# A change to a kernel

A Trainium2 kernel in raw Bass. Each change is traced through the code before it is run; then its result is given, and at the end why.

## The inputs

From the reference program:

~~~python
kernel_name = 'mk_adj_preln_d4_adj_r2_e1b605'
~~~

The reference program's inputs, by name, type and shape:

~~~text
x: float32 [128, 128, 128]
adj: float32 [128, 128]
L0_gnn_Wg0: float32 [128, 128]
L0_gnn_bg0: float32 [128]
L0_gnn_Wg1: float32 [128, 128]
L0_gnn_bg1: float32 [128]
L0_gnn_Wih: float32 [4, 512, 128]
L0_gnn_Whh: float32 [4, 512, 128]
L0_gnn_bih: float32 [4, 512]
L0_gnn_bhh: float32 [4, 512]
L1_gnn_Wqkv: float32 [128, 384]
L1_gnn_Wo: float32 [128, 128]
L2_gnn_W: float32 [3, 128, 128]
L2_gnn_bias: float32 [128]
L3_gnn_W_lin: float32 [128, 128]
L3_gnn_W_val: float32 [128, 128]
L3_gnn_a: float32 [4, 32]
L3_gnn_W_out: float32 [128, 128]
L3_gnn_src: int32 [256]
L3_gnn_dst: int32 [256]
~~~

## The kernel

This version passes the check below. Parts that the changes do not touch are left out, as marked.

~~~python
from contextlib import ExitStack
import concourse.bass as bass
from concourse import mybir
F32 = mybir.dt.float32
F32R = mybir.dt.float32r
I32 = mybir.dt.int32
ALU = mybir.AluOpType
ACT = mybir.ActivationFunctionType
AXX = mybir.AxisListType.X
P = 128
EPS = 1e-5
LOG_EPS = 1e-8
NEG = -1e30
CUT = -3e38
SLOPE = 0.2
I, F, G, O = range(4)
def sync_names(nc, ctx, names):
    return {n: ctx.enter_context(nc.semaphore(n)) for n in names.split()}
def four_layers(nc, x_in, adj, adjT, Wg0, bg0, Wg1, bg1, WihT, WhhT, bihT, bhhT, WqkvT, Wo, W2, bias2,
                WlvT, a_col, WoutT, src_row, src_col, dst_row, dst_col, out):
    B = x_in.shape[0]
    T = C = P
    SKIPS = WihT.shape[1] // (4 * P)
    HEADS = a_col.shape[1]
    DH = C // HEADS
    E = src_row.shape[1]
    EC = E // P
    NB = 16
    TURNS = B // NB
    with ExitStack() as ctx:
        def sb(name, shape, dt=F32):
            return ctx.enter_context(nc.sbuf_tensor(name, shape, dt))
        passed = ctx.enter_context(nc.semaphore("passed"))
        def wait_apart(eng, sem, value):
            eng.wait_ge(sem, value)
            eng.sem_inc(passed, 1)
        def scope():
            stack = ctx.enter_context(ExitStack())
            return stack, lambda name, shape, dt=F32: stack.enter_context(nc.sbuf_tensor(name, shape, dt))
        x = sb("x", [P, B, C])
        ps = ctx.enter_context(nc.psum_tensor("ps", [P, 8, 512], F32))
        ident = sb("ident", [P, P])
# ... lines 43 to 54 left out
        w_lv = sb("w_lv", [P, 2, P])
        w_out = sb("w_out", [P, P])
        a_blk = sb("a_blk", [P, HEADS])
        iota_p = sb("iota_p", [P, EC])
        hot_s = sb("hot_s", [P, E])
        hot_d = sb("hot_d", [P, E])
        hot_sd = sb("hot_sd", [P, E])
        hot_sT = sb("hot_sT", [P, EC, P])
        hot_dT = sb("hot_dT", [P, EC, P])
        same = sb("same", [P, EC, E])
        cut_f = sb("cut_f", [P, E])
        cut_b = sb("cut_b", [P, E])
        log_a = sb("log_a", [P, EC])
        half = sb("half", [P, NB])
        stats = sb("stats", [P, NB, 6])
        mv = sb("mv", [P, NB, 2])
        rstd = sb("rstd", [P, NB])
        hn = sb("hn", [P, NB, C])
# ... lines 73 to 75 left out
        part, tmp = scope()
# ... lines 77 to 98 left out
        S = sync_names(nc, ctx, "ld_x0 ld_x ld_w made pool_link dve_link act_link pe_link")
        with nc.Block() as block:
            @block.sync
            def _(sp):
                sp.dma_start(x[:, 0:NB, :], x_in[0:NB].rearrange("b t c -> t b c")).then_inc(S["ld_x0"], 16)
                for dst, s in ((w_g[:, 0], Wg0), (w_g[:, 1], Wg1), (w_raw[:, 0], WihT),
                               (w_raw[:, 1], WhhT), (b_ih[:], bihT), (b_hh[:], bhhT),
# ... lines 106 to 120 left out
            def _(pool):
                n = [0]
                def link(ins):
                    n[0] += 1
                    ins.then_inc(S["pool_link"], 1)
                    pool.wait_ge(S["pool_link"], n[0])
# ... lines 127 to 146 left out
                link(nc.gpsimd.affine_select(out=a_blk[:], in_=a_blk[:], compare_op=ALU.is_ge, fill=0.0,
                                             base=DH - 1, pattern=[[DH, HEADS]], channel_multiplier=-1))
                nc.gpsimd.memset(log_a[:], 0.0).then_inc(S["made"], 1)
            @block.vector
            def _(dve):
                n = [0]
                def link(ins):
                    n[0] += 1
                    ins.then_inc(S["dve_link"], 1)
                    dve.wait_ge(S["dve_link"], n[0])
# ... lines 157 to 185 left out
                link(nc.vector.tensor_tensor(hot_sd[:], hot_s[:], hot_d[:], ALU.add))
# ... lines 187 to 199 left out
                link(nc.vector.tensor_reduce(rank[:], picked[:], AXX, ALU.add))
                nc.vector.tensor_scalar(rank[:], rank[:], LOG_EPS, None, ALU.add).then_inc(S["made"], 1)
            @block.scalar
            def _(act):
                act.wait_ge(S["made"], 4)
                nc.scalar.activation(log_a[:], rank[:], ACT.Ln).then_inc(S["act_link"], 1)
            @block.tensor
            def _(pe):
# ... lines 208 to 225 left out
        part.close()
        def norm_stats(b0, k, n, done, slot=0):
            for j in range(k, k + n):
                nc.vector.bn_stats(stats[:, slot + j],
                                   x[:, bass.ds(b0 + j, 1), :].rearrange("p a c -> p (a c)")).then_inc(done, 1)
        def norm_aggr(k, n, done):
            for j in range(k, k + n):
                nc.vector.bn_aggr(mv[:, j], stats[:, j]).then_inc(done, 1)
        def norm_apply(b0, k, n, done, slot=0):
            for j in range(k, k + n):
                nc.vector.tensor_scalar(hn[:, slot + j], x[:, bass.ds(b0 + j, 1), :].rearrange("p a c -> p (a c)"),
                                        mv[:, slot + j, 0:1], rstd[:, slot + j:slot + j + 1], ALU.subtract,
                                        ALU.mult).then_inc(done, 1)
        GB = NB // 2
        CH = GB * T // 512
        CB = 512 // T
        hT = tmp0("hT", [P, 2, GB, T])
        u = tmp0("u", [P, 2, GB, C])
        H = tmp0("H", [P, 2, GB, T])
# ... lines 245 to 257 left out
        NS = len(steps)
# ... lines 259 to 261 left out
        TG, TP = gates_before[NS], parts_before[NS]
        TRANSPOSE, U0, A0, U1, A1, STEP = range(6)
        OUT = STEP + NS
        ITEMS = OUT + 1
        BEHIND = 1
        def interleave(engine, item):
            def turn(i, first, last):
                for n in range(ITEMS):
                    item(i, 0, n, not last, not first)
                    if n >= BEHIND:
                        item(i, 1, n - BEHIND, not last, not first)
                    elif not first:
                        item(i - 1, 1, n - BEHIND + ITEMS, True, True)
# ... lines 275 to 280 left out
        def at(buf, p, j, b0, nb, w):
            return buf[:, b0:b0 + nb, j:j + p * (w - 1) + 1:p]
        inner = [not st[2] for st in steps[:-1]]
        def lo_sem(g, k):
            return sa(g, "a_lo" if inner[k] else "a_lo_end")
        def lo_count(i, k):
            kinds = [z == inner[k] for z in inner]
            return i * sum(kinds) + sum(kinds[:k + 1])
        def flat(buf, nb, w):
            return buf[:, 0:nb * w].rearrange("p (b w) -> p b w", b=nb)
# ... lines 291 to 296 left out
        A = [sync_names(nc, ctx, " ".join(f"{n}{g}" for n in
# ... lines 298 to 300 left out
        def sa(g, name):
            return A[g][f"{name}{g}"]
# ... lines 303 to 504 left out
        part, tmp = scope()
        W1 = 4
        QB = NB // W1
# ... lines 508 to 515 left out
        S = sync_names(nc, ctx, "b_stats b_aggr b_var b_rstd b_aff b_hn b_hTp b_hT b_qp b_q b_sp b_s b_max b_e b_pTp "
                                "b_pT b_yp b_y b_op b_inv b_o")
        def bank(g, k):
            return ps[:, 2 * g + k]
        def by4(ap, n=QB):
            return ap.rearrange("p (b t) -> p b t", b=n)
        with nc.Block() as block:
            @block.gpsimd
            def _(pool):
                with pool.Fori(0, TURNS) as i:
                    wait_apart(pool, S["b_aggr"], i * NB + NB)
                    nc.gpsimd.tensor_scalar(rstd[:], mv[:, :, 1], EPS, None, ALU.add).then_inc(S["b_var"], 1)
                    pool.wait_ge(S["b_var"], i + 1)
                    nc.gpsimd.tensor_tensor(rstd[:], rstd[:], half[:], ALU.pow).then_inc(S["b_rstd"], 1)
                    for g in range(W1):
                        wait_apart(pool, S["b_aff"], i * NB + (g + 1) * QB)
                        nc.gpsimd.tensor_scalar(hn[:, g * QB:(g + 1) * QB], hn[:, g * QB:(g + 1) * QB], 0.0, None,
                                                ALU.max).then_inc(S["b_hn"], 1)
            @block.vector
            def _(dve):
                def norm(i, g):
                    norm_stats(i * NB, g * QB, QB, S["b_stats"])
                    wait_apart(dve, S["b_stats"], i * NB + (g + 1) * QB)
                    norm_aggr(g * QB, QB, S["b_aggr"])
# ... lines 540 to 634 left out
        part, tmp = scope()
# ... lines 636 to 638 left out
        S = sync_names(nc, ctx, "c_stats c_aggr c_var c_rstd c_aff c_hn c_xb c_zp c_z0 c_z12 c_op c_o")
        with nc.Block() as block:
            @block.gpsimd
            def _(pool):
                def turn(i, first):
                    wait_apart(pool, S["c_aggr"], i * NB + NB)
                    nc.gpsimd.tensor_scalar(rstd[:], mv[:, :, 1], EPS, None, ALU.add).then_inc(S["c_var"], 1)
                    pool.wait_ge(S["c_var"], i + 1)
                    nc.gpsimd.tensor_tensor(rstd[:], rstd[:], half[:], ALU.pow).then_inc(S["c_rstd"], 1)
                    for g in range(W1):
                        wait_apart(pool, S["c_aff"], i * NB + (g + 1) * QB)
                        nc.gpsimd.tensor_scalar(hn[:, g * QB:(g + 1) * QB], hn[:, g * QB:(g + 1) * QB], 0.0, None,
                                                ALU.max).then_inc(S["c_hn"], 1)
                    for g in range(W1):
                        if not first:
                            pool.wait_ge(S["c_o"], i * W1 - W1 + g + 1)
                        nc.gpsimd.tensor_tensor(xb[:, g * QB:(g + 1) * QB], x[:, bass.ds(i * NB + g * QB, QB), :],
                                                bias2_bc[:].unsqueeze(1).to_broadcast([P, QB, C]),
                                                ALU.add).then_inc(S["c_xb"], 1)
                turn(0, True)
                with pool.Fori(1, TURNS) as i:
                    turn(i, False)
# ... lines 661 to 690 left out
            @block.scalar
            def _(act):
                with act.Fori(0, TURNS) as i:
                    for g in range(W1):
                        act.wait_ge(S["c_zp"], i * W1 + g + 1)
                        nc.scalar.activation(z12[:, g].rearrange("p b k t -> p (b k t)").rearrange(
                            "p (a n) -> p a n", a=2), ps[:, 4 * (g % 2) + 1:4 * (g % 2) + 3],
                                             ACT.Copy).then_inc(S["c_z12"], 1)
            @block.tensor
            def _(pe):
                def turn(i, first):
                    for h in range(2):
                        for g in (2 * h, 2 * h + 1):
# ... lines 704 to 731 left out
        part, tmp = scope()
        SB = P // HEADS
        SUPER = B // SB
        NG = SB // QB
        xq = tmp("xq", [P, 2, QB, C])
        xv = tmp("xv", [P, SB, C])
        rl = tmp("rl", [P, 2, 2, 512])
        lr = tmp("lr", [P, 2, QB, E])
        hT3 = tmp("hT3", [P, 2, QB, T])
        lg = tmp("lg", [P, EC, P])
        lgT = tmp("lgT", [P, E])
        fwd = tmp("fwd", [P, E])
        bwd = tmp("bwd", [P, E])
        expT = tmp("expT", [P, E])
        ex = tmp("ex", [P, EC, P])
        att = tmp("att", [P, EC, P])
        va = tmp("va", [P, 2, EC, QB, C])
        y3 = tmp("y3", [P, 2, QB, T])
        S = sync_names(nc, ctx, "d_stats d_aggr d_var d_rstd d_aff d_hn d_hTp d_hT d_xp d_xq d_xv d_zp d_rl d_lr d_lgp d_lg "
                                "d_lgTp d_lgT d_fb d_m d_sub d_exp d_exTp d_ex d_denp d_att d_vp d_va d_yp d_y "
                                "d_op d_o d_st")
        LGB = 7
        with nc.Block() as block:
            @block.gpsimd
            def _(pool):
                with pool.Fori(0, B // NB) as i:
                    wait_apart(pool, S["d_aggr"], i * NB + NB)
                    nc.gpsimd.tensor_scalar(rstd[:], mv[:, :, 1], EPS, None, ALU.add).then_inc(S["d_var"], 1)
                    pool.wait_ge(S["d_var"], i + 1)
                    nc.gpsimd.tensor_tensor(rstd[:], rstd[:], half[:], ALU.pow).then_inc(S["d_rstd"], 1)
            @block.sync
            def _(sp):
                with sp.Fori(0, B // QB) as i:
                    sp.wait_ge(S["d_o"], i + 1)
                    sp.dma_start(out[bass.ds(i * QB, QB)].rearrange("b t c -> t b c"),
                                 x[:, bass.ds(i * QB, QB), :]).then_inc(S["d_st"], 16)
                sp.wait_ge(S["d_st"], 16 * (B // QB))
            @block.vector
            def _(dve):
                with dve.Fori(0, SUPER) as s:
                    for n in range(0, NG, 2):
                        if n % 4 == 0:
                            i = s * (SB // NB) + n // 4
                            norm_stats(i * NB, 0, NB, S["d_stats"])
                            wait_apart(dve, S["d_stats"], i * NB + NB)
                            norm_aggr(0, NB, S["d_aggr"])
                            dve.wait_ge(S["d_rstd"], i + 1)
                            norm_apply(i * NB, 0, NB, S["d_hn"])
                        for g in range(2):
                            dve.wait_ge(S["d_xp"], s * NG + n + g + 1)
                            nc.vector.tensor_copy(xv[:, (n + g) * QB:(n + g + 1) * QB],
                                                  by4(ps[:, 3 * g + 2])).then_inc(S["d_xv"], 1)
                        for g in range(2):
                            for k in range(2):
                                dve.wait_ge(S["d_rl"], (s * NG + n + g) * 2 + k + 1)
                                nc.vector.scalar_tensor_tensor(
                                    lr[:, g, 2 * k:2 * k + 2].rearrange("p b e -> p (b e)"), ps[:, 3 * g + k], SLOPE,
                                    rl[:, g, k], ALU.mult, ALU.add).then_inc(S["d_lr"], 1)
                    dve.wait_ge(S["d_lgp"], s * NG + NG)
                    for c in range(EC):
                        nc.vector.tensor_scalar(lg[:, c], ps[:, LGB, c * P:(c + 1) * P], log_a[:, c:c + 1], None,
                                                ALU.add).then_inc(S["d_lg"], 1)
                    dve.wait_ge(S["d_lgTp"], s + 1)
                    nc.vector.tensor_copy(lgT[:], ps[:, 0, 0:E]).then_inc(S["d_lgT"], 1)
                    dve.wait_ge(S["d_lgT"], s + 1)
                    nc.vector.tensor_tensor_scan(fwd[:], cut_f[:], lgT[:], 0.0, ALU.add, ALU.max).then_inc(S["d_fb"], 1)
                    nc.vector.tensor_tensor_scan(bwd[:, ::-1], cut_b[:, ::-1], lgT[:, ::-1], 0.0, ALU.add,
                                                 ALU.max).then_inc(S["d_fb"], 1)
                    dve.wait_ge(S["d_fb"], 2 * s + 2)
                    nc.vector.tensor_tensor(fwd[:], fwd[:], bwd[:], ALU.max).then_inc(S["d_m"], 1)
                    dve.wait_ge(S["d_m"], s + 1)
                    nc.vector.tensor_tensor(bwd[:], lgT[:], fwd[:], ALU.subtract).then_inc(S["d_sub"], 1)
                    dve.wait_ge(S["d_exTp"], s + 1)
                    nc.vector.tensor_copy(ex[:].rearrange("p c n -> p (c n)"), ps[:, 1, 0:E]).then_inc(S["d_ex"], 1)
                    dve.wait_ge(S["d_denp"], s + 1)
                    nc.vector.reciprocal(att[:].rearrange("p c n -> p (c n)"), ps[:, 2, 0:E]).then_inc(S["d_ex"], 1)
                    dve.wait_ge(S["d_ex"], 2 * s + 2)
                    nc.vector.tensor_tensor(att[:], att[:], ex[:], ALU.mult).then_inc(S["d_att"], 1)
                    dve.wait_ge(S["d_att"], s + 1)
                    for n in range(NG):
                        g = n % 2
                        for c in range(EC):
                            dve.wait_ge(S["d_vp"], (s * NG + n) * EC + c + 1)
                            nc.vector.tensor_tensor(
                                va[:, g, c].rearrange("p b (h d) -> p (b h) d", h=HEADS),
                                ps[:, 3 * g + c].rearrange("p (n d) -> p n d", d=DH),
                                att[:, c, n * QB * HEADS:(n + 1) * QB * HEADS].unsqueeze(2).to_broadcast(
                                    [P, QB * HEADS, DH]), ALU.mult).then_inc(S["d_va"], 1)
                        if n > 0:
                            m = n - 1
                            dve.wait_ge(S["d_op"], s * NG + m + 1)
                            xs = x[:, bass.ds(s * SB + m * QB, QB), :]
                            nc.vector.tensor_tensor(xs, xs, by4(ps[:, 3 * (m % 2) + 2]), ALU.add).then_inc(S["d_o"], 1)
                    dve.wait_ge(S["d_op"], s * NG + NG)
                    xs = x[:, bass.ds(s * SB + (NG - 1) * QB, QB), :]
                    nc.vector.tensor_tensor(xs, xs, by4(ps[:, 3 * ((NG - 1) % 2) + 2]), ALU.add).then_inc(S["d_o"], 1)
            @block.scalar
            def _(act):
                with act.Fori(0, SUPER) as s:
                    for n in range(0, NG, 2):
                        for g in range(2):
                            act.wait_ge(S["d_hTp"], s * NG + n + g + 1)
                            nc.scalar.activation(hT3[:, g], by4(ps[:, 3 * g]), ACT.Relu).then_inc(S["d_hT"], 1)
                        for g in range(2):
                            act.wait_ge(S["d_xp"], s * NG + n + g + 1)
                            nc.scalar.activation(xq[:, g], by4(ps[:, 3 * g + 1]), ACT.Copy).then_inc(S["d_xq"], 1)
                        for g in range(2):
                            for k in range(2):
                                act.wait_ge(S["d_zp"], (s * NG + n + g) * 2 + k + 1)
                                nc.scalar.activation(rl[:, g, k], ps[:, 3 * g + k], ACT.Relu,
                                                     scale=1.0 - SLOPE).then_inc(S["d_rl"], 1)
                    act.wait_ge(S["d_sub"], s + 1)
                    nc.scalar.activation(expT[:], bwd[:], ACT.Exp).then_inc(S["d_exp"], 1)
                    for n in range(NG):
                        g = n % 2
                        act.wait_ge(S["d_yp"], s * NG + n + 1)
                        nc.scalar.activation(y3[:, g], by4(ps[:, 6]), ACT.Copy).then_inc(S["d_y"], 1)
            @block.tensor
            def _(pe):
                def turn(s, first):
                    for h in range(NG // 2):
                        ns = (2 * h, 2 * h + 1)
                        for n in ns:
                            g = n % 2
                            if h > 0:
                                pe.wait_ge(S["d_lr"], (s * NG + n - 1) * 2)
                            elif not first:
                                pe.wait_ge(S["d_o"], s * NG - 2 + g + 1)
                            pe.wait_ge(S["d_hn"], (s * NG + n + 1) * QB)
                            for b in range(QB):
                                ins = nc.tensor.transpose(ps[:, 3 * g, b * T:(b + 1) * T], hn[:, (n % 4) * QB + b],
                                                          ident[:])
                            ins.then_inc(S["d_hTp"], 1)
                        for n in ns:
                            g = n % 2
                            pe.wait_ge(S["d_hT"], s * NG + n + 1)
                            for k in range(2):
                                for b in range(QB):
                                    ins = nc.tensor.matmul(ps[:, 3 * g + 1 + k, b * C:(b + 1) * C], hT3[:, g, b],
                                                           w_lv[:, k], start=True, stop=True)
                            ins.then_inc(S["d_xp"], 1)
                        for n in ns:
                            g = n % 2
                            pe.wait_ge(S["d_xq"], s * NG + n + 1)
                            pe.wait_ge(S["d_xv"], s * NG + n + 1)
                            for k in range(2):
                                for b in range(2):
                                    ins = nc.tensor.matmul(ps[:, 3 * g + k, b * E:(b + 1) * E], xq[:, g, 2 * k + b],
                                                           hot_sd[:], start=True, stop=True)
                                ins.then_inc(S["d_zp"], 1)
                        for n in ns:
                            g = n % 2
                            pe.wait_ge(S["d_lr"], (s * NG + n + 1) * 2)
                            for b in range(QB):
                                for c in range(EC):
                                    col = c * P + (n * QB + b) * HEADS
                                    ins = nc.tensor.matmul(ps[:, LGB, col:col + HEADS],
                                                           lr[:, g, b, c * P:(c + 1) * P], a_blk[:],
                                                           start=True, stop=True)
                            ins.then_inc(S["d_lgp"], 1)
                    pe.wait_ge(S["d_lg"], s * EC + EC)
                    for c in range(EC):
                        ins = nc.tensor.transpose(ps[:, 0, c * P:(c + 1) * P], lg[:, c], ident[:])
                    ins.then_inc(S["d_lgTp"], 1)
                    pe.wait_ge(S["d_exp"], s + 1)
                    for c in range(EC):
                        ins = nc.tensor.transpose(ps[:, 1, c * P:(c + 1) * P], expT[:, c * P:(c + 1) * P], ident[:])
                    ins.then_inc(S["d_exTp"], 1)
                    pe.wait_ge(S["d_ex"], 2 * s + 1)
                    for c in range(EC):
                        for k in range(EC):
                            ins = nc.tensor.matmul(ps[:, 2, c * P:(c + 1) * P], same[:, k, c * P:(c + 1) * P], ex[:, k],
                                                   start=(k == 0), stop=(k == EC - 1))
                    ins.then_inc(S["d_denp"], 1)
                    pe.wait_ge(S["d_att"], s + 1)
                    for n in range(NG + 1):
                        if n < NG:
                            g = n % 2
                            if n >= 2:
                                pe.wait_ge(S["d_va"], (s * NG + n - 1) * EC)
                            for c in range(EC):
                                nc.tensor.matmul(ps[:, 3 * g + c], hot_d[:, c * P:(c + 1) * P],
                                                 xv[:, n * QB:(n + 1) * QB].rearrange("p b c -> p (b c)"),
                                                 start=True, stop=True).then_inc(S["d_vp"], 1)
                        if n > 0:
                            m = n - 1
                            g = m % 2
                            pe.wait_ge(S["d_va"], (s * NG + m + 1) * EC)
                            if m > 0:
                                pe.wait_ge(S["d_y"], s * NG + m)
                            for b in range(QB):
                                for c in range(EC):
                                    ins = nc.tensor.matmul(ps[:, 6, b * T:(b + 1) * T], va[:, g, c, b], hot_sT[:, c],
                                                           start=(c == 0), stop=(c == EC - 1))
                            ins.then_inc(S["d_yp"], 1)
                            pe.wait_ge(S["d_y"], s * NG + m + 1)
                            if m >= 2:
                                pe.wait_ge(S["d_o"], s * NG + m - 1)
                            for b in range(QB):
                                ins = nc.tensor.matmul(ps[:, 3 * g + 2, b * C:(b + 1) * C], y3[:, g, b], w_out[:],
                                                       start=True, stop=True)
                            ins.then_inc(S["d_op"], 1)
                turn(0, True)
                with pe.Fori(1, SUPER) as s:
                    turn(s, False)
def kernel(x, adj, L0_gnn_Wg0, L0_gnn_bg0, L0_gnn_Wg1, L0_gnn_bg1, L0_gnn_Wih, L0_gnn_Whh, L0_gnn_bih, L0_gnn_bhh,
# ... lines 938 to 942 left out
    def lay(a):
        return np.ascontiguousarray(a)
# ... lines 945 to 962 left out
    for name, a in laid.items():
        a = lay(a)
        arrays[f"in_{name}"] = a
        args[name] = nc.dram_tensor(f"in_{name}", a.shape, mybir.dt.from_np(a.dtype), kind="ExternalInput").ap()
    out = nc.dram_tensor("out", x.shape, F32, kind="ExternalOutput").ap()
# ... lines 968 to 970 left out
~~~

## The check

Each version is built for the chip and then run in the instruction-level simulator with its race detector on. The run must end, and the outputs must be finite and agree with the reference within bounds. A version can fail by a data race, a semaphore race, a deadlock, NaN or inf, wrong values, a read of memory that it has not written, or a refusal by the build. The simulator fills memory that was never written with NaN and refuses most reads of bytes that still belong to an earlier tile.

## Change 1, to the kernel above

~~~diff
--- before.py
+++ after.py
@@ -57,8 +57,8 @@
         a_blk = sb("a_blk", [P, HEADS])
         iota_p = sb("iota_p", [P, EC])
         hot_s = sb("hot_s", [P, E])
-        hot_d = sb("hot_d", [P, E])
-        hot_sd = sb("hot_sd", [P, E])
+        hot_d = sb("hot_d", [P, E], F32R)
+        hot_sd = sb("hot_sd", [P, E], F32R)
         hot_sT = sb("hot_sT", [P, EC, P])
         hot_dT = sb("hot_dT", [P, EC, P])
         same = sb("same", [P, EC, E])
@@ -183,7 +183,7 @@
                 link(nc.vector.tensor_copy(w_vo[:], ps[:, 3, P:2 * P]))
                 link(nc.vector.tensor_scalar(hot_s[:], srt[:, 0], iota_p[:, 0:1], None, ALU.is_equal))
                 link(nc.vector.tensor_scalar(hot_d[:], srt[:, 1], iota_p[:, 0:1], None, ALU.is_equal))
-                link(nc.vector.tensor_tensor(hot_sd[:], hot_s[:], hot_d[:], ALU.add))
+                link(nc.vector.tensor_tensor(hot_sd[:], hot_s[:], hot_d[:].bitcast(F32), ALU.add))
                 nc.vector.memset(is_less[:], 0.0).then_inc(S["made"], 1)
                 for c in range(EC):
                     link(nc.vector.tensor_scalar(hot_sT[:, c], iota_e[:, 0:P], srt_col[:, c, 0:1], None, ALU.is_equal))
@@ -730,210 +730,270 @@
                     turn(i, False)
         part.close()
         part, tmp = scope()
-        SB = P // HEADS
-        SUPER = B // SB
-        NG = SB // QB
-        xq = tmp("xq", [P, 2, QB, C])
-        xv = tmp("xv", [P, SB, C])
-        rl = tmp("rl", [P, 2, 2, 512])
-        lr = tmp("lr", [P, 2, QB, E])
-        hT3 = tmp("hT3", [P, 2, QB, T])
-        lg = tmp("lg", [P, EC, P])
-        lgT = tmp("lgT", [P, E])
-        fwd = tmp("fwd", [P, E])
-        bwd = tmp("bwd", [P, E])
-        expT = tmp("expT", [P, E])
-        ex = tmp("ex", [P, EC, P])
-        att = tmp("att", [P, EC, P])
-        va = tmp("va", [P, 2, EC, QB, C])
-        y3 = tmp("y3", [P, 2, QB, T])
-        S = sync_names(nc, ctx, "d_stats d_aggr d_var d_rstd d_aff d_hn d_hTp d_hT d_xp d_xq d_xv d_zp d_rl d_lr d_lgp d_lg "
-                                "d_lgTp d_lgT d_fb d_m d_sub d_exp d_exTp d_ex d_denp d_att d_vp d_va d_yp d_y "
-                                "d_op d_o d_st")
-        LGB = 7
+        NG = B // QB
+        GH = QB * HEADS
+        BH = B * HEADS // P
+        xv = tmp("xv", [P, B, C])
+        hT3 = tmp("hT3", [P, QB, T])
+        xq_hi = tmp("xq_hi", [P, QB, C], F32R)
+        xq_lo = tmp("xq_lo", [P, QB, C], F32R)
+        rl = tmp("rl", [P, 2, 512])
+        lr = tmp("lr", [P, QB, E])
+        lg = tmp("lg", [P, EC, B * HEADS])
+        S = sync_names(nc, ctx, "d_stats d_aggr d_var d_rstd d_hn d_hTp d_hT d_xp d_xqh d_xql d_xv d_zp d_rl d_lr "
+                                "d_lgp d_lg")
         with nc.Block() as block:
+            def steps_of(engine, step):
+                step(0, False, True, True, True)
+                with engine.Fori(1, NG - 3) as n:
+                    step(n, True, True, True, True)
+                for n in range(NG - 3, NG):
+                    step(n, True, n + 1 < NG, n + 2 < NG, n + 3 < NG)
             @block.gpsimd
             def _(pool):
-                with pool.Fori(0, B // NB) as i:
-                    wait_apart(pool, S["d_aggr"], i * NB + NB)
-                    nc.gpsimd.tensor_scalar(rstd[:], mv[:, :, 1], EPS, None, ALU.add).then_inc(S["d_var"], 1)
-                    pool.wait_ge(S["d_var"], i + 1)
-                    nc.gpsimd.tensor_tensor(rstd[:], rstd[:], half[:], ALU.pow).then_inc(S["d_rstd"], 1)
+                with pool.Fori(0, NG) as n:
+                    wait_apart(pool, S["d_aggr"], n * QB + QB)
+                    nc.gpsimd.tensor_scalar(rstd[:, 0:QB], mv[:, 0:QB, 1], EPS, None, ALU.add).then_inc(S["d_var"], 1)
+                    pool.wait_ge(S["d_var"], n + 1)
+                    nc.gpsimd.tensor_tensor(rstd[:, 0:QB], rstd[:, 0:QB], half[:, 0:QB], ALU.pow).then_inc(
+                        S["d_rstd"], 1)
+            @block.vector
+            def _(dve):
+                def norm_sums(n):
+                    norm_stats(n * QB, 0, QB, S["d_stats"])
+                    wait_apart(dve, S["d_stats"], n * QB + QB)
+                    norm_aggr(0, QB, S["d_aggr"])
+                def step(n, _before, has1, has2, has3):
+                    dve.wait_ge(S["d_xqh"], n + 1)
+                    nc.vector.tensor_tensor(xq_lo[:], by4(ps[:, 1]), xq_hi[:].bitcast(F32), ALU.subtract).then_inc(
+                        S["d_xql"], 1)
+                    if has2:
+                        dve.wait_ge(S["d_hTp"], n + 2)
+                        dve.wait_ge(S["d_rstd"], n + 3)
+                        norm_apply((n + 2) * QB, 0, QB, S["d_hn"])
+                    if has3:
+                        norm_sums(n + 3)
+                    for k in range(2):
+                        dve.wait_ge(S["d_rl"], n * 2 + k + 1)
+                        nc.vector.scalar_tensor_tensor(
+                            lr[:, 2 * k:2 * k + 2].rearrange("p b e -> p (b e)"), ps[:, 3 + k], SLOPE, rl[:, k],
+                            ALU.mult, ALU.add).then_inc(S["d_lr"], 1)
+                    if _before:
+                        add_log(n - 1)
+                def add_log(n):
+                    dve.wait_ge(S["d_lgp"], n + 1)
+                    nc.vector.tensor_tensor(lg[:, :, bass.ds(n * GH, GH)],
+                                            ps[:, 5, 0:EC * GH].rearrange("p (c m) -> p c m", c=EC),
+                                            log_a[:].unsqueeze(2).to_broadcast([P, EC, GH]), ALU.add).then_inc(
+                                                S["d_lg"], 1)
+                norm_sums(0)
+                dve.wait_ge(S["d_rstd"], 1)
+                norm_apply(0, 0, QB, S["d_hn"])
+                norm_sums(1)
+                dve.wait_ge(S["d_hTp"], 1)
+                dve.wait_ge(S["d_rstd"], 2)
+                norm_apply(QB, 0, QB, S["d_hn"])
+                norm_sums(2)
+                steps_of(dve, step)
+                add_log(NG - 1)
+            @block.scalar
+            def _(act):
+                def relu_hT(n):
+                    act.wait_ge(S["d_hTp"], n + 1)
+                    nc.scalar.activation(hT3[:], by4(ps[:, 0]), ACT.Relu).then_inc(S["d_hT"], 1)
+                def step(n, _before, has1, has2, has3):
+                    act.wait_ge(S["d_xp"], n + 1)
+                    nc.scalar.activation(xq_hi[:], by4(ps[:, 1]), ACT.Copy).then_inc(S["d_xqh"], 1)
+                    nc.scalar.activation(xv[:, bass.ds(n * QB, QB), :], by4(ps[:, 2]), ACT.Copy).then_inc(
+                        S["d_xv"], 1)
+                    if has1:
+                        relu_hT(n + 1)
+                    for k in range(2):
+                        act.wait_ge(S["d_zp"], n * 2 + k + 1)
+                        if k == 0 and _before:
+                            act.wait_ge(S["d_lr"], n * 2)
+                        nc.scalar.activation(rl[:, k], ps[:, 3 + k], ACT.Relu, scale=1.0 - SLOPE).then_inc(
+                            S["d_rl"], 1)
+                relu_hT(0)
+                steps_of(act, step)
+            @block.tensor
+            def _(pe):
+                def transpose(n):
+                    pe.wait_ge(S["d_hn"], n * QB + QB)
+                    for b in range(QB):
+                        ins = nc.tensor.transpose(ps[:, 0, b * T:(b + 1) * T], hn[:, b], ident[:])
+                    ins.then_inc(S["d_hTp"], 1)
+                def logits(n):
+                    pe.wait_ge(S["d_lr"], n * 2 + 2)
+                    for b in range(QB):
+                        for c in range(EC):
+                            col = c * GH + b * HEADS
+                            ins = nc.tensor.matmul(ps[:, 5, col:col + HEADS], lr[:, b, c * P:(c + 1) * P], a_blk[:],
+                                                   start=True, stop=True)
+                    ins.then_inc(S["d_lgp"], 1)
+                def step(n, before, has1, has2, has3):
+                    pe.wait_ge(S["d_hT"], n + 1)
+                    if before:
+                        pe.wait_ge(S["d_xv"], n)
+                    for k in range(2):
+                        for b in range(QB):
+                            ins = nc.tensor.matmul(ps[:, 1 + k, b * C:(b + 1) * C], hT3[:, b], w_lv[:, k],
+                                                   start=True, stop=True)
+                    ins.then_inc(S["d_xp"], 1)
+                    if before:
+                        logits(n - 1)
+                    if has1:
+                        transpose(n + 1)
+                    pe.wait_ge(S["d_xqh"], n + 1)
+                    pe.wait_ge(S["d_xql"], n + 1)
+                    for k in range(2):
+                        for b in range(2):
+                            dst = ps[:, 3 + k, b * E:(b + 1) * E]
+                            nc.tensor.matmul(dst, xq_hi[:, 2 * k + b], hot_sd[:], start=True, stop=False)
+                            ins = nc.tensor.matmul(dst, xq_lo[:, 2 * k + b], hot_sd[:], start=False, stop=True)
+                        ins.then_inc(S["d_zp"], 1)
+                transpose(0)
+                steps_of(pe, step)
+                pe.wait_ge(S["d_lg"], NG - 1)
+                logits(NG - 1)
+        fwd = tmp("fwd", [P, BH, E])
+        bwd = tmp("bwd", [P, BH, E])
+        expT = tmp("expT", [P, BH, E])
+        ex = tmp("ex", [P, EC, B * HEADS])
+        att = tmp("att", [P, EC, B * HEADS])
+        xv_hi = tmp("xv_hi", [P, QB * C], F32R)
+        xv_lo = tmp("xv_lo", [P, QB * C], F32R)
+        va = tmp("va", [P, EC, QB, C])
+        y3 = tmp("y3", [P, QB, T])
+        S = sync_names(nc, ctx, "e_lgTp e_fb e_m e_sub e_exp e_exTp e_ex e_denp e_inv e_att e_xvh e_xvl e_vp e_va "
+                                "e_yp e_y e_op e_o e_st")
+        with nc.Block() as block:
             @block.sync
             def _(sp):
-                with sp.Fori(0, B // QB) as i:
-                    sp.wait_ge(S["d_o"], i + 1)
-                    sp.dma_start(out[bass.ds(i * QB, QB)].rearrange("b t c -> t b c"),
-                                 x[:, bass.ds(i * QB, QB), :]).then_inc(S["d_st"], 16)
-                sp.wait_ge(S["d_st"], 16 * (B // QB))
+                with sp.Fori(0, NG) as n:
+                    sp.wait_ge(S["e_o"], n + 1)
+                    sp.dma_start(out[bass.ds(n * QB, QB)].rearrange("b t c -> t b c"),
+                                 x[:, bass.ds(n * QB, QB), :]).then_inc(S["e_st"], 16)
+                sp.wait_ge(S["e_st"], 16 * NG)
+            @block.gpsimd
+            def _(pool):
+                def low_values(n):
+                    pool.wait_ge(S["e_xvh"], n + 1)
+                    nc.gpsimd.tensor_tensor(xv_lo[:], xv[:, bass.ds(n * QB, QB), :].rearrange("p b c -> p (b c)"),
+                                            xv_hi[:].bitcast(F32), ALU.subtract).then_inc(S["e_xvl"], 1)
+                with pool.Fori(0, NG) as n:
+                    low_values(n)
             @block.vector
             def _(dve):
-                with dve.Fori(0, SUPER) as s:
-                    for n in range(0, NG, 2):
-                        if n % 4 == 0:
-                            i = s * (SB // NB) + n // 4
-                            norm_stats(i * NB, 0, NB, S["d_stats"])
-                            wait_apart(dve, S["d_stats"], i * NB + NB)
-                            norm_aggr(0, NB, S["d_aggr"])
-                            dve.wait_ge(S["d_rstd"], i + 1)
-                            norm_apply(i * NB, 0, NB, S["d_hn"])
-                        for g in range(2):
-                            dve.wait_ge(S["d_xp"], s * NG + n + g + 1)
-                            nc.vector.tensor_copy(xv[:, (n + g) * QB:(n + g + 1) * QB],
-                                                  by4(ps[:, 3 * g + 2])).then_inc(S["d_xv"], 1)
-                        for g in range(2):
-                            for k in range(2):
-                                dve.wait_ge(S["d_rl"], (s * NG + n + g) * 2 + k + 1)
-                                nc.vector.scalar_tensor_tensor(
-                                    lr[:, g, 2 * k:2 * k + 2].rearrange("p b e -> p (b e)"), ps[:, 3 * g + k], SLOPE,
-                                    rl[:, g, k], ALU.mult, ALU.add).then_inc(S["d_lr"], 1)
-                    dve.wait_ge(S["d_lgp"], s * NG + NG)
+                for s in range(BH):
+                    src = ps[:, s // 2, (s % 2) * E:(s % 2 + 1) * E]
+                    dve.wait_ge(S["e_lgTp"], s + 1)
+                    nc.vector.tensor_tensor_scan(fwd[:, s], cut_f[:], src, 0.0, ALU.add, ALU.max).then_inc(
+                        S["e_fb"], 1)
+                    nc.vector.tensor_tensor_scan(bwd[:, s, ::-1], cut_b[:, ::-1], src[:, ::-1], 0.0, ALU.add,
+                                                 ALU.max).then_inc(S["e_fb"], 1)
+                    dve.wait_ge(S["e_fb"], 2 * s + 2)
+                    nc.vector.tensor_tensor(fwd[:, s], fwd[:, s], bwd[:, s], ALU.max).then_inc(S["e_m"], 1)
+                    dve.wait_ge(S["e_m"], s + 1)
+                    nc.vector.tensor_tensor(bwd[:, s], src, fwd[:, s], ALU.subtract).then_inc(S["e_sub"], 1)
+                for c in range(EC):
+                    dve.wait_ge(S["e_exTp"], BH)
+                    nc.vector.tensor_copy(ex[:, c], ps[:, 2 + c]).then_inc(S["e_ex"], 1)
+                for c in range(EC):
+                    dve.wait_ge(S["e_denp"], c + 1)
+                    nc.vector.reciprocal(att[:, c], ps[:, 4 + c]).then_inc(S["e_inv"], 1)
+                for c in range(EC):
+                    dve.wait_ge(S["e_inv"], c + 1)
+                    nc.vector.tensor_tensor(att[:, c], att[:, c], ex[:, c], ALU.mult).then_inc(S["e_att"], 1)
+                dve.wait_ge(S["e_att"], EC)
+                def weigh(n):
                     for c in range(EC):
-                        nc.vector.tensor_scalar(lg[:, c], ps[:, LGB, c * P:(c + 1) * P], log_a[:, c:c + 1], None,
-                                                ALU.add).then_inc(S["d_lg"], 1)
-                    dve.wait_ge(S["d_lgTp"], s + 1)
-                    nc.vector.tensor_copy(lgT[:], ps[:, 0, 0:E]).then_inc(S["d_lgT"], 1)
-                    dve.wait_ge(S["d_lgT"], s + 1)
-                    nc.vector.tensor_tensor_scan(fwd[:], cut_f[:], lgT[:], 0.0, ALU.add, ALU.max).then_inc(S["d_fb"], 1)
-                    nc.vector.tensor_tensor_scan(bwd[:, ::-1], cut_b[:, ::-1], lgT[:, ::-1], 0.0, ALU.add,
-                                                 ALU.max).then_inc(S["d_fb"], 1)
-                    dve.wait_ge(S["d_fb"], 2 * s + 2)
-                    nc.vector.tensor_tensor(fwd[:], fwd[:], bwd[:], ALU.max).then_inc(S["d_m"], 1)
-                    dve.wait_ge(S["d_m"], s + 1)
-                    nc.vector.tensor_tensor(bwd[:], lgT[:], fwd[:], ALU.subtract).then_inc(S["d_sub"], 1)
-                    dve.wait_ge(S["d_exTp"], s + 1)
-                    nc.vector.tensor_copy(ex[:].rearrange("p c n -> p (c n)"), ps[:, 1, 0:E]).then_inc(S["d_ex"], 1)
-                    dve.wait_ge(S["d_denp"], s + 1)
-                    nc.vector.reciprocal(att[:].rearrange("p c n -> p (c n)"), ps[:, 2, 0:E]).then_inc(S["d_ex"], 1)
-                    dve.wait_ge(S["d_ex"], 2 * s + 2)
-                    nc.vector.tensor_tensor(att[:], att[:], ex[:], ALU.mult).then_inc(S["d_att"], 1)
-                    dve.wait_ge(S["d_att"], s + 1)
-                    for n in range(NG):
-                        g = n % 2
-                        for c in range(EC):
-                            dve.wait_ge(S["d_vp"], (s * NG + n) * EC + c + 1)
-                            nc.vector.tensor_tensor(
-                                va[:, g, c].rearrange("p b (h d) -> p (b h) d", h=HEADS),
-                                ps[:, 3 * g + c].rearrange("p (n d) -> p n d", d=DH),
-                                att[:, c, n * QB * HEADS:(n + 1) * QB * HEADS].unsqueeze(2).to_broadcast(
-                                    [P, QB * HEADS, DH]), ALU.mult).then_inc(S["d_va"], 1)
-                        if n > 0:
-                            m = n - 1
-                            dve.wait_ge(S["d_op"], s * NG + m + 1)
-                            xs = x[:, bass.ds(s * SB + m * QB, QB), :]
-                            nc.vector.tensor_tensor(xs, xs, by4(ps[:, 3 * (m % 2) + 2]), ALU.add).then_inc(S["d_o"], 1)
-                    dve.wait_ge(S["d_op"], s * NG + NG)
-                    xs = x[:, bass.ds(s * SB + (NG - 1) * QB, QB), :]
-                    nc.vector.tensor_tensor(xs, xs, by4(ps[:, 3 * ((NG - 1) % 2) + 2]), ALU.add).then_inc(S["d_o"], 1)
+                        dve.wait_ge(S["e_vp"], n * EC + c + 1)
+                        nc.vector.tensor_tensor(
+                            va[:, c].rearrange("p b (h d) -> p (b h) d", h=HEADS),
+                            ps[:, c].rearrange("p (n d) -> p n d", d=DH),
+                            att[:, c, bass.ds(n * GH, GH)].unsqueeze(2).to_broadcast([P, GH, DH]),
+                            ALU.mult).then_inc(S["e_va"], 1)
+                def finish(n):
+                    xs = x[:, bass.ds(n * QB, QB), :]
+                    dve.wait_ge(S["e_op"], n + 1)
+                    nc.vector.tensor_tensor(xs, xs, by4(ps[:, 7]), ALU.add).then_inc(S["e_o"], 1)
+                weigh(0)
+                with dve.Fori(0, NG - 1) as n:
+                    weigh(n + 1)
+                    finish(n)
+                finish(NG - 1)
             @block.scalar
             def _(act):
-                with act.Fori(0, SUPER) as s:
-                    for n in range(0, NG, 2):
-                        for g in range(2):
-                            act.wait_ge(S["d_hTp"], s * NG + n + g + 1)
-                            nc.scalar.activation(hT3[:, g], by4(ps[:, 3 * g]), ACT.Relu).then_inc(S["d_hT"], 1)
-                        for g in range(2):
-                            act.wait_ge(S["d_xp"], s * NG + n + g + 1)
-                            nc.scalar.activation(xq[:, g], by4(ps[:, 3 * g + 1]), ACT.Copy).then_inc(S["d_xq"], 1)
-                        for g in range(2):
-                            for k in range(2):
-                                act.wait_ge(S["d_zp"], (s * NG + n + g) * 2 + k + 1)
-                                nc.scalar.activation(rl[:, g, k], ps[:, 3 * g + k], ACT.Relu,
-                                                     scale=1.0 - SLOPE).then_inc(S["d_rl"], 1)
-                    act.wait_ge(S["d_sub"], s + 1)
-                    nc.scalar.activation(expT[:], bwd[:], ACT.Exp).then_inc(S["d_exp"], 1)
-                    for n in range(NG):
-                        g = n % 2
-                        act.wait_ge(S["d_yp"], s * NG + n + 1)
-                        nc.scalar.activation(y3[:, g], by4(ps[:, 6]), ACT.Copy).then_inc(S["d_y"], 1)
+                def high_values(n, before):
+                    if before:
+                        act.wait_ge(S["e_vp"], n * EC)
+                        act.wait_ge(S["e_xvl"], n)
+                    nc.scalar.activation(xv_hi[:], xv[:, bass.ds(n * QB, QB), :].rearrange("p b c -> p (b c)"),
+                                         ACT.Copy).then_inc(S["e_xvh"], 1)
+                def copy_y(n):
+                    act.wait_ge(S["e_yp"], n + 1)
+                    nc.scalar.activation(y3[:], by4(ps[:, 6]), ACT.Copy).then_inc(S["e_y"], 1)
+                high_values(0, False)
+                for s in range(BH):
+                    act.wait_ge(S["e_sub"], s + 1)
+                    nc.scalar.activation(expT[:, s], bwd[:, s], ACT.Exp).then_inc(S["e_exp"], 1)
+                high_values(1, True)
+                with act.Fori(0, NG - 2) as n:
+                    copy_y(n)
+                    high_values(n + 2, True)
+                copy_y(NG - 2)
+                copy_y(NG - 1)
             @block.tensor
             def _(pe):
-                def turn(s, first):
-                    for h in range(NG // 2):
-                        ns = (2 * h, 2 * h + 1)
-                        for n in ns:
-                            g = n % 2
-                            if h > 0:
-                                pe.wait_ge(S["d_lr"], (s * NG + n - 1) * 2)
-                            elif not first:
-                                pe.wait_ge(S["d_o"], s * NG - 2 + g + 1)
-                            pe.wait_ge(S["d_hn"], (s * NG + n + 1) * QB)
-                            for b in range(QB):
-                                ins = nc.tensor.transpose(ps[:, 3 * g, b * T:(b + 1) * T], hn[:, (n % 4) * QB + b],
-                                                          ident[:])
-                            ins.then_inc(S["d_hTp"], 1)
-                        for n in ns:
-                            g = n % 2
-                            pe.wait_ge(S["d_hT"], s * NG + n + 1)
-                            for k in range(2):
-                                for b in range(QB):
-                                    ins = nc.tensor.matmul(ps[:, 3 * g + 1 + k, b * C:(b + 1) * C], hT3[:, g, b],
-                                                           w_lv[:, k], start=True, stop=True)
-                            ins.then_inc(S["d_xp"], 1)
-                        for n in ns:
-                            g = n % 2
-                            pe.wait_ge(S["d_xq"], s * NG + n + 1)
-                            pe.wait_ge(S["d_xv"], s * NG + n + 1)
-                            for k in range(2):
-                                for b in range(2):
-                                    ins = nc.tensor.matmul(ps[:, 3 * g + k, b * E:(b + 1) * E], xq[:, g, 2 * k + b],
-                                                           hot_sd[:], start=True, stop=True)
-                                ins.then_inc(S["d_zp"], 1)
-                        for n in ns:
-                            g = n % 2
-                            pe.wait_ge(S["d_lr"], (s * NG + n + 1) * 2)
-                            for b in range(QB):
-                                for c in range(EC):
-                                    col = c * P + (n * QB + b) * HEADS
-                                    ins = nc.tensor.matmul(ps[:, LGB, col:col + HEADS],
-                                                           lr[:, g, b, c * P:(c + 1) * P], a_blk[:],
-                                                           start=True, stop=True)
-                            ins.then_inc(S["d_lgp"], 1)
-                    pe.wait_ge(S["d_lg"], s * EC + EC)
+                for s in range(BH):
                     for c in range(EC):
-                        ins = nc.tensor.transpose(ps[:, 0, c * P:(c + 1) * P], lg[:, c], ident[:])
-                    ins.then_inc(S["d_lgTp"], 1)
-                    pe.wait_ge(S["d_exp"], s + 1)
+                        ins = nc.tensor.transpose(ps[:, s // 2, (s % 2) * E + c * P:(s % 2) * E + (c + 1) * P],
+                                                  lg[:, c, s * P:(s + 1) * P], ident[:])
+                    ins.then_inc(S["e_lgTp"], 1)
+                for s in range(BH):
+                    pe.wait_ge(S["e_exp"], s + 1)
                     for c in range(EC):
-                        ins = nc.tensor.transpose(ps[:, 1, c * P:(c + 1) * P], expT[:, c * P:(c + 1) * P], ident[:])
-                    ins.then_inc(S["d_exTp"], 1)
-                    pe.wait_ge(S["d_ex"], 2 * s + 1)
+                        ins = nc.tensor.transpose(ps[:, 2 + c, s * P:(s + 1) * P], expT[:, s, c * P:(c + 1) * P],
+                                                  ident[:])
+                    ins.then_inc(S["e_exTp"], 1)
+                pe.wait_ge(S["e_ex"], EC)
+                for c in range(EC):
+                    for k in range(EC):
+                        ins = nc.tensor.matmul(ps[:, 4 + c], same[:, k, c * P:(c + 1) * P], ex[:, k],
+                                               start=(k == 0), stop=(k == EC - 1))
+                    ins.then_inc(S["e_denp"], 1)
+                def values(n):
+                    pe.wait_ge(S["e_xvh"], n + 1)
+                    pe.wait_ge(S["e_xvl"], n + 1)
                     for c in range(EC):
-                        for k in range(EC):
-                            ins = nc.tensor.matmul(ps[:, 2, c * P:(c + 1) * P], same[:, k, c * P:(c + 1) * P], ex[:, k],
-                                                   start=(k == 0), stop=(k == EC - 1))
-                    ins.then_inc(S["d_denp"], 1)
-                    pe.wait_ge(S["d_att"], s + 1)
-                    for n in range(NG + 1):
-                        if n < NG:
-                            g = n % 2
-                            if n >= 2:
-                                pe.wait_ge(S["d_va"], (s * NG + n - 1) * EC)
-                            for c in range(EC):
-                                nc.tensor.matmul(ps[:, 3 * g + c], hot_d[:, c * P:(c + 1) * P],
-                                                 xv[:, n * QB:(n + 1) * QB].rearrange("p b c -> p (b c)"),
-                                                 start=True, stop=True).then_inc(S["d_vp"], 1)
-                        if n > 0:
-                            m = n - 1
-                            g = m % 2
-                            pe.wait_ge(S["d_va"], (s * NG + m + 1) * EC)
-                            if m > 0:
-                                pe.wait_ge(S["d_y"], s * NG + m)
-                            for b in range(QB):
-                                for c in range(EC):
-                                    ins = nc.tensor.matmul(ps[:, 6, b * T:(b + 1) * T], va[:, g, c, b], hot_sT[:, c],
-                                                           start=(c == 0), stop=(c == EC - 1))
-                            ins.then_inc(S["d_yp"], 1)
-                            pe.wait_ge(S["d_y"], s * NG + m + 1)
-                            if m >= 2:
-                                pe.wait_ge(S["d_o"], s * NG + m - 1)
-                            for b in range(QB):
-                                ins = nc.tensor.matmul(ps[:, 3 * g + 2, b * C:(b + 1) * C], y3[:, g, b], w_out[:],
-                                                       start=True, stop=True)
-                            ins.then_inc(S["d_op"], 1)
-                turn(0, True)
-                with pe.Fori(1, SUPER) as s:
-                    turn(s, False)
+                        nc.tensor.matmul(ps[:, c], hot_d[:, c * P:(c + 1) * P], xv_hi[:], start=True, stop=False)
+                        nc.tensor.matmul(ps[:, c], hot_d[:, c * P:(c + 1) * P], xv_lo[:], start=False,
+                                         stop=True).then_inc(S["e_vp"], 1)
+                def aggregate(n):
+                    pe.wait_ge(S["e_va"], n * EC + EC)
+                    for b in range(QB):
+                        for c in range(EC):
+                            ins = nc.tensor.matmul(ps[:, 6, b * T:(b + 1) * T], va[:, c, b], hot_sT[:, c],
+                                                   start=(c == 0), stop=(c == EC - 1))
+                    ins.then_inc(S["e_yp"], 1)
+                def project(n, before):
+                    pe.wait_ge(S["e_y"], n + 1)
+                    if before:
+                        pe.wait_ge(S["e_o"], n)
+                    for b in range(QB):
+                        ins = nc.tensor.matmul(ps[:, 7, b * C:(b + 1) * C], y3[:, b], w_out[:], start=True, stop=True)
+                    ins.then_inc(S["e_op"], 1)
+                values(0)
+                aggregate(0)
+                values(1)
+                project(0, False)
+                with pe.Fori(1, NG - 1) as n:
+                    aggregate(n)
+                    values(n + 1)
+                    project(n, True)
+                aggregate(NG - 1)
+                project(NG - 1, True)
 def kernel(x, adj, L0_gnn_Wg0, L0_gnn_bg0, L0_gnn_Wg1, L0_gnn_bg1, L0_gnn_Wih, L0_gnn_Whh, L0_gnn_bih, L0_gnn_bhh,
            L1_gnn_Wqkv, L1_gnn_Wo, L2_gnn_W, L2_gnn_bias, L3_gnn_W_lin, L3_gnn_W_val, L3_gnn_a, L3_gnn_W_out,
            L3_gnn_src, L3_gnn_dst):
~~~

### Trace

1. The hunks in order.
   - Setup: `hot_d` and `hot_sd` become F32R, and `hot_sd`'s add reads `hot_d` through a bitcast.
   - Block d: the per-`SUPER` stage becomes a pipeline over `NG = B // QB` groups. It uses PSUM bank 0 (hT), 1 and 2 (projections), 3 and 4 (z) and 5 (logits). Its buffers are `xv`, `hT3`, `xq_hi`, `xq_lo`, `rl`, `lr`, `lg`; its semaphores are the new `d_` set.
   - Block e: softmax over all groups, then values, aggregation and projection. It uses banks 0 to 7, `fwd`, `bwd`, `expT`, `ex`, `att`, `xv_hi`, `xv_lo`, `va`, `y3` and the `e_` semaphores.

2. Setup types. `hot_s` is written and linked, then `hot_d`, then the add with output `hot_sd`. Both operands are in SBUF and 4 bytes wide. The one-hot values 0, 1, 2 are unaffected by a reduced mantissa. In the printed lines the matmuls on `hot_sd` and `hot_d` take F32R on both sides. The types agree.

3. Shapes. `QB = NB // W1 = 4`. Two slices of width E fill one 512-column bank, so E = 256 and EC = 2. `ps[:, 2 + c]` receives B*HEADS columns by whole bank, so B*HEADS = 512 and BH = 4. The slice `(s % 2) * E` then puts s = 0, 1 in bank 0 and s = 2, 3 in bank 1. GH = 4*HEADS, and `ps[:, 5, 0:EC * GH]` fits a bank. Some of the allocations are in unprinted lines, so the space total cannot be formed.

4. Norm pipeline. `norm_sums(0)`, pool's rstd, `norm_apply(0)`, `norm_sums(1)`. Could pool overwrite `rstd` while apply(0) reads it? Pool's turn 1 waits `d_aggr` >= 8. Those aggregates are issued after apply(0) on VectorE, whose queue is strict FIFO, and follow a wait on `d_stats`. `mv` is rewritten only after `d_rstd` showed that pool had read it. `hn` is rewritten by apply(1) only after `d_hTp` >= 1, and apply(n+2) waits `d_hTp` >= n+2. These close.

5. Banks 0, 1 and 2 and the operands.
   - `transpose(n+1)` writes bank 0 after PE has waited `d_hT` >= n+1, the relu's read.
   - `hT3` is rewritten by `relu_hT(n+1)` after `d_xp` >= n+1.
   - PE step n writes banks 1 and 2 after `d_xv` >= n. Its `d_xql` wait in step n-1 covers VectorE's read of bank 1, and `d_xqh` covers ScalarE's.
   - ScalarE and VectorE read bank 1 in sequence because of `dve.wait_ge(S["d_xqh"], n + 1)`.
   - `xq_hi` and `xq_lo` are rewritten only after `d_zp` has reached 2n+2.

6. Banks 3 and 4. PE's z matmuls of step n follow `logits(n-1)`, which waited `d_lr` >= 2n; that covers VectorE's last reads of both banks. `rl` is protected by `act.wait_ge(S["d_lr"], n * 2)`. `lr` is rewritten in step n only after `d_rl`, which needs z(n), issued after logits(n-1) on PE; matmuls complete in program order. Closed.

7. Bank 5. Question: what holds `logits(n-1)` back until `add_log(n-2)` has read the bank?
   - Writer: `pe.wait_ge(S["d_lr"], n * 2 + 2)` inside `logits`.
   - Reader: `add_log`, called at the end of VectorE's step, `if _before: add_log(n - 1)`, after both `d_lr` increments of that step.
   - PE step 1: logits(0) waits `d_lr` >= 2 and raises `d_lgp` to 1. Nothing is pending on the bank.
   - VectorE step 1: the two `lr` writes bring `d_lr` to 4, then add_log(0) waits `d_lgp` >= 1 and reads bank 5.
   - PE step 2: waits `d_hT` >= 3, `d_xv` >= 2, projects, then logits(1) waits `d_lr` >= 4, which was met before add_log(0) ran. It writes the same columns of bank 5.

8. Could another wait order it indirectly? `d_hT` = 3 comes from `relu_hT(2)` in ScalarE's step 1, which depends on transpose(2) and so on apply(2), in VectorE's step 0. `d_xv` = 2 comes from ScalarE's step 1, ahead of its `rl` work. PE's own earlier `d_xql` >= 2 is at the start of VectorE's step 1. None of these follows add_log(0). `d_lg` is waited only once, `pe.wait_ge(S["d_lg"], NG - 1)`, before the last logits. So from step 2 to step NG-1 the write of bank 5 is unordered with the previous group's read. For a middle trip, n = 5: logits(4) waits `d_lr` >= 10, while add_log(3) follows the tenth increment. The PSUM page of the Trainium skill makes an overlap of a TensorE write with a VectorE read of one bank and quadrant a collision, and the read could also see the next group's logits. This is a true unordered pair.

9. Block e, the start. PE issues the transposes for s = 0..3 with no wait between. After s = 0, `e_lgTp` = 1 releases VectorE's scan of `ps[:, 0, 0:256]`; at the same time PE writes s = 1 into `ps[:, 0, 256:512]`, the same bank. The columns differ, but the same PSUM page of the skill says that disjoint columns of a bank and quadrant still collide. The same occurs for s = 2 and 3 in bank 1. A second unordered bank pair.

10. Remaining block e, briefly.
   - Exp transposes write banks 2 and 3, read only after `e_exTp` >= 4. Denominators use banks 4 and 5, each read after its own `e_denp`.
   - `values(0)` overwrites banks 0 and 1 after PE's `e_exp` >= 4 wait, which implies all `e_sub` reads are done.
   - `values(n+1)` follows aggregate(n)'s `e_va` wait. Bank 6 is guarded by `e_y` in project, bank 7 by `e_o`.
   - `xv_hi` is guarded by `e_vp` and `e_xvl`. `xv_lo` is rewritten after `e_xvh`, which follows `e_vp`.
   - Progress: high_values(n+2) needs values(n+1), which needs aggregate(n) and weigh(n); no cycle. GpSimd touches no PSUM.

11. Weighing. The bank 5 pair is met first in program order, in block d at group 2, and is unordered on every schedule; the bank sharing in block e is a second instance of the same class. No deadlock or illegal operand was found in the printed lines. The forecast is a data race on PSUM bank 5 between `logits` and `add_log`.

Verdict before the run: it fails with a data race (chance of passing: 5 in 100).

### Result

The version failed with a data race.

~~~text
PsumBankConflict: PSUM bank conflict (core 0): PE WRITE(ps) and the earlier DVE READ(ps) both use PSUM bank 5, partitions 0-31, and nothing orders them: the earlier instruction is DVE instruction #2470 and engine PE is only synchronized with DVE instructions through #2469.
Prior Instruction I-5769 : DVE TensorTensor out=[dt.float32@lg_set:R[DVE_tmp_5776][[1024, 128], [512, 2], [1, 16]]] in=[dt.float32@ps_set+2560:[[4096, 128], [1, 32]], dt.float32@log_a_set:[[2, 128], [1, 2], [0, 16]]] op=AluOpType.add  update:S[d_lg]++1
Current Instruction I-5943 :  PE Matmult wait:S[d_lr]>=R[PE_tmp_5940] out=[dt.float32@ps_set+2560:[[4096, 128], [1, 4]]] in=[dt.float32@a_blk_set:[[4, 128], [1, 4]], dt.float32@lr_set:[[1024, 128], [1, 128]]] start_tensor_calc=True stop_tensor_calc=True tile_size=(128, 128) tile_position=(0, 0) 
~~~

## Trying a fix

Steps 7 and 8 found it: PE's `I-5943` is `logits`, released by `d_lr` alone, and DVE's #2470 (`I-5769`) is the unawaited `add_log` on bank 5. `logits(n)` must wait for `d_lg` >= n. Step 9's shared banks are mended too, with one bank per `s`.

~~~diff
--- before.py
+++ after.py
@@ -826,4 +826,5 @@
                 def logits(n):
                     pe.wait_ge(S["d_lr"], n * 2 + 2)
+                    pe.wait_ge(S["d_lg"], n)
                     for b in range(QB):
                         for c in range(EC):
@@ -887,5 +888,5 @@
             def _(dve):
                 for s in range(BH):
-                    src = ps[:, s // 2, (s % 2) * E:(s % 2 + 1) * E]
+                    src = ps[:, 4 + s, 0:E]
                     dve.wait_ge(S["e_lgTp"], s + 1)
                     nc.vector.tensor_tensor_scan(fwd[:, s], cut_f[:], src, 0.0, ALU.add, ALU.max).then_inc(
@@ -949,5 +950,5 @@
                 for s in range(BH):
                     for c in range(EC):
-                        ins = nc.tensor.transpose(ps[:, s // 2, (s % 2) * E + c * P:(s % 2) * E + (c + 1) * P],
+                        ins = nc.tensor.transpose(ps[:, 4 + s, c * P:(c + 1) * P],
                                                   lg[:, c, s * P:(s + 1) * P], ident[:])
                     ins.then_inc(S["e_lgTp"], 1)
~~~

`d_lg` >= n means `add_log(n-1)` has read bank 5; it needs only `logits(n-1)`, so no cycle arises. With BH = 4 the score transposes get banks 4 to 7, and the denominators reuse 4 and 5 only after every `e_sub`, through `e_exp`. No space is added. The main risk is a fault in block e, or in the values, that the early stop hid. Chance of passing: 85 in 100.

The patched version passed the check.

The run confirms the patch as a whole; neither the added wait nor the bank move was tested alone, so the bank move is not proven needed, and nothing was run on a chip. It cures the fault, giving up the overlap of `logits(n)` with `add_log(n-1)`. The forecast's "it needs only `logits(n-1)`" is false: `add_log(n-1)` also follows step n's `d_rl`, hence its z matmuls, all before `logits(n)`. The kept `pe.wait_ge(S["d_lg"], NG - 1)` is now redundant.

## Why change 1 failed

The deciding rule stands in the message: PE and VectorE on one bank and quadrant must be ordered.

In the kernel before the change each group had its own columns of bank `LGB`, read after `d_lgp` counted all groups and rewritten only after PE's wait on `d_lg`.

A chip is exposed too: by the PSUM page an overlap raises `PSUM_COLLISION` and corrupts reads, and a late read could take the next group's logits.

The trace in hindsight. The forecast of the trace was right. Steps 7 and 8 decided it, and both hold. The middle trip also recounts: ten increments before `add_log(3)`.

Step 3's inferred B*HEADS = 512 is confirmed by the stride 512 in the message, whose shape also gives GH = 16.

Step 9's second fault, transposes for s = 1 beside the scan of s = 0 in bank 0, follows from the code and the same bank rule but was not run alone. The patched version does not have it: it gives each s its own bank through `ps[:, 4 + s, 0:E]`.

To carry over. When a per-group pipeline reuses one PSUM bank, check that each write is ordered, directly or through a chain of waits, after the last read of that bank and quadrant by another engine. A semaphore raised by an earlier instruction of the reading engine does not give that order. Check too that a TensorE write issued without a wait does not share a bank and quadrant with another engine's read that is already released.
